# A change to a kernel

A Trainium2 kernel in raw Bass. Each change is traced through the code before it is run; then its result is given, and at the end why.

## The reference

~~~python
import numpy as np
import jax
import jax.numpy as jnp
def _softmax(x, axis=-1):
    return jax.nn.softmax(x, axis=axis)
def _gelu(x):
    return jax.nn.gelu(x, approximate=True)
def _silu(x):
    return jax.nn.silu(x)
def _sigmoid(x):
    return jax.nn.sigmoid(x)
def _layernorm(x, axis=-1, eps=1e-05):
    m = jnp.mean(x, axis=axis, keepdims=True)
    v = jnp.var(x, axis=axis, keepdims=True)
    return (x - m) / jnp.sqrt(v + eps)
def _scatter_add(tgt, idx, src, axis=0):
    return tgt.at[idx].add(src)
def _segment_sum(src, seg, n):
    return jax.ops.segment_sum(src, seg, n)
kernel_name = 'mk_rec_standalone_d1_rec_r8_078547'
def setup_inputs(seed: int=0):
    np.random.seed(seed)
    _w = jnp.asarray
    def _rec_inputs():
        import jax
        import jax.numpy as jnp
        _rk = jax.random.key(seed)
        r_inputs = -4.11716e-05 + 1 * jax.random.normal(jax.random.fold_in(_rk, 1), (2048, 64, 256), jnp.float32)
        return r_inputs
    r_inputs = _rec_inputs()
    def _L0_rec_setup():
        import jax, jax.numpy as jnp
        import numpy as np
        B, N, D = (1024, 64, 256)
        key = jax.random.key(seed)
        inputs = jax.random.normal(key, (B, N, D), dtype=jnp.float32)
        return {'inputs': inputs}
    _L0_rec_all = _L0_rec_setup()
    _L0_rec_in = {k: v for k, v in _L0_rec_all.items() if k in ()}
    del _L0_rec_all
    return {'r_inputs': r_inputs}
def reference(r_inputs):
    import jax
    import jax.numpy as jnp
    def _L0_rec_ref(inputs):
        import jax, jax.numpy as jnp
        import numpy as np
        B, N, D = (1024, 64, 256)
        Z = jnp.einsum('bnd,bmd->bnm', inputs, inputs)
        n = inputs.shape[1]
        li, lj = jnp.tril_indices(n, k=-1)
        return Z[:, li, lj]
    y = _L0_rec_ref(r_inputs)
    return y
_drawn_inputs = setup_inputs
def setup_inputs(seed=0):
    import zlib
    import numpy as np
    out = dict(_drawn_inputs(seed))
    spreads = {}
    factors = {}
    for name, (base, spread) in spreads.items():
        noise = np.random.default_rng([zlib.crc32(name.encode()), seed]).standard_normal(out[name].shape)
        drawn = base * np.exp(spread * noise) if base else spread * noise
        out[name] = jnp.asarray(drawn.astype(out[name].dtype))
    for name, factor in factors.items():
        out[name] = (out[name] * factor).astype(out[name].dtype)
    return out
~~~

## The kernel

This version passes the check below.

~~~python
from contextlib import ExitStack
import concourse.bass as bass
from concourse import mybir
F32 = mybir.dt.float32
PARTS = 128
HALF = PARTS // 2
BLOCK = 32
QUADRANTS = PARTS // BLOCK
SIDES = 2
def first_column(i):
    return i * (i - 1) // 2
def gram_lower_triangle(nc: bass.Bass, x: bass.AP, y: bass.AP):
    BATCHES, ROWS, DIM = x.shape
    PACKED = y.shape[1]
    JOINED = ROWS // BLOCK
    CHUNKS = DIM // BLOCK
    SLOTS = 2
    TILE = QUADRANTS * SIDES * SLOTS
    TILES = BATCHES // TILE
    PER_SIDE = QUADRANTS * SLOTS
    IN_RING = 8
    RING = 3
    BANKS = 4
    ARRAY_TILES = QUADRANTS * SIDES
    BEFORE_LOOP = TILES % RING
    LATE_CHUNK = CHUNKS - 2
    GROUP_TILES = 8
    GROUP = GROUP_TILES * TILE
    GROUPS = TILES // GROUP_TILES
    KEPT = GROUP // SIDES
    RUNS = KEPT // BLOCK
    PIECES = 4
    PIECE = ROWS // PIECES
    PIECE_LAG = GROUP_TILES + 2
    STORE_LAG = PIECE_LAG + 2 * PIECES + 2 + IN_RING
    x_pairs = x.rearrange("b (i r) d -> (b i) (r d)", r=JOINED)
    with ExitStack() as stack:
        def sbuf(name, shape):
            return stack.enter_context(nc.sbuf_tensor(name, shape, F32))
        def semaphore(name):
            return stack.enter_context(nc.semaphore(name))
        x_in = sbuf("x_in", [PARTS, IN_RING, SIDES * SLOTS, JOINED * DIM])
        x_turned = sbuf("x_turned", [PARTS, RING, SIDES * SLOTS, CHUNKS, ROWS])
        products = sbuf("products", [PARTS, 2, ROWS, KEPT])
        row_halves = sbuf("row_halves", [PARTS, ROWS, RUNS, BLOCK])
        packed_rows = sbuf("packed_rows", [PARTS, 2, RUNS, PACKED])
        banks = [stack.enter_context(nc.psum_tensor(f"slot_banks{s}", [PARTS, BANKS, 8, ROWS], F32))
                 for s in range(SLOTS)]
        loaded = [semaphore(f"loaded{k}") for k in range(IN_RING)]
        turned = [semaphore(f"turned{j}") for j in range(RING)]
        multiplied = [semaphore(f"slot_multiplied{s}") for s in range(SLOTS)]
        kept = [[semaphore(f"kept{j}_{s}") for s in range(SLOTS)] for j in range(RING)]
        rows_turned = semaphore("rows_turned")
        packed_home = semaphore("packed_home")
        packed_across = semaphore("packed_across")
        stored = [semaphore(f"stored{b}") for b in range(2)]
        block = stack.enter_context(nc.Block())
        turned_ahead = [RING if j >= BEFORE_LOOP else 0 for j in range(RING)]
        kept_ahead = [(turned_ahead[j], RING if j + 1 >= BEFORE_LOOP else 0) for j in range(RING)]
        def turned_value(t):
            return turned_ahead[t % RING] + (t // RING + 1) * RING
        def kept_value(t, slot):
            return kept_ahead[t % RING][slot] + (t // RING + 1) * RING
        @block.sync
        def _(sync):
            def load(t):
                k = t % IN_RING
                if t >= IN_RING:
                    sync.wait_ge(turned[(t - IN_RING) % RING], turned_value(t - IN_RING))
                sync.dma_start(x_in[:, k], x_pairs[t * TILE * BLOCK:(t + 1) * TILE * BLOCK].rearrange(
                    "(k p) e -> p k e", p=PARTS)).then_inc(loaded[k], 16)
            def store(group):
                buffer = group % 2
                sync.wait_ge(packed_home, (group + 1) * PIECES)
                sync.wait_ge(packed_across, (group + 1) * (PIECES // 2))
                for run in range(RUNS):
                    first = group * GROUP + run * BLOCK * SIDES
                    rows = y[first:first + BLOCK * SIDES].rearrange("(t s u) c -> s t u c", s=SIDES, u=PER_SIDE)
                    for side in range(SIDES):
                        sync.dma_start(rows[side], packed_rows[side * HALF:side * HALF + BLOCK, buffer, run]).then_inc(
                            stored[buffer], 16)
            for t in range(TILES):
                load(t)
                group, behind = divmod(t - STORE_LAG, GROUP_TILES)
                if group >= 0 and behind == 0:
                    store(group)
            for group in range((TILES - 1 - STORE_LAG) // GROUP_TILES + 1, GROUPS):
                store(group)
            for b in range(2):
                sync.wait_ge(stored[b], (GROUPS - b + 1) // 2 * SIDES * RUNS * 16)
        @block.gpsimd
        def _(pool):
            for j in range(RING):
                if turned_ahead[j]:
                    pool.sem_inc(turned[j], turned_ahead[j])
                for slot in range(SLOTS):
                    if kept_ahead[j][slot]:
                        pool.sem_inc(kept[j][slot], kept_ahead[j][slot])
            for group in range(GROUPS):
                buffer = group % 2
                if group >= 2:
                    pool.wait_ge(stored[buffer], group // 2 * SIDES * RUNS * 16)
                for piece in range(PIECES // 2, PIECES):
                    pool.wait_ge(rows_turned, group * PIECES + piece + 1)
                    for i in range(max(BLOCK + 1, piece * PIECE), (piece + 1) * PIECE):
                        for side in range(SIDES):
                            first = side * HALF
                            last = nc.gpsimd.tensor_copy(
                                packed_rows[first:first + BLOCK, buffer, :,
                                            first_column(i) + BLOCK:first_column(i) + i],
                                row_halves[first + BLOCK:first + HALF, i, :, 0:i - BLOCK])
                    last.then_inc(packed_across, 1)
        @block.vector
        def _(dve):
            def turn(t):
                k, j = t % IN_RING, t % RING
                dve.wait_ge(loaded[k], (t // IN_RING + 1) * 16)
                if t >= RING:
                    dve.wait_ge(multiplied[SLOTS - 1], (t - RING + 1) * ARRAY_TILES)
                nc.vector.transpose(
                    x_turned[:, j].rearrange("p k c (i r) -> p k r c i", r=JOINED),
                    x_in[:, k].rearrange("p k (r c d) -> p k r c d", r=JOINED, c=CHUNKS)).then_inc(turned[j], RING)
            def turn_rows(group, piece):
                rows = slice(piece * PIECE, (piece + 1) * PIECE)
                if piece == 0:
                    last = (group + 1) * GROUP_TILES - 1
                    dve.wait_ge(kept[last % RING][SLOTS - 1], kept_value(last, SLOTS - 1))
                if group > 0:
                    dve.wait_ge(packed_home, (group - 1) * PIECES + piece + 1)
                    if piece >= PIECES // 2:
                        dve.wait_ge(packed_across, (group - 1) * (PIECES // 2) + piece - PIECES // 2 + 1)
                nc.vector.transpose(
                    row_halves[:, rows].rearrange("p i h j -> p (i h) j"),
                    products[:, group % 2, rows, :].rearrange("p i (h q) -> p (i h) q", q=BLOCK)).then_inc(
                    rows_turned, 1)
            for t in range(TILES):
                turn(t)
                group, behind = divmod(t - PIECE_LAG, GROUP_TILES)
                if group >= 0 and behind % 2 == 0:
                    turn_rows(group, behind // 2)
            for n in range((TILES - 1 - PIECE_LAG) // 2 + 1, GROUPS * PIECES):
                turn_rows(n // PIECES, n % PIECES)
        @block.tensor
        def _(pe):
            def multiply(j, step, first_of_all=False):
                pe.wait_ge(turned[j], step)
                for slot in range(SLOTS):
                    if slot > 0 and not first_of_all:
                        pe.wait_ge(kept[(j - 1) % RING][slot], step)
                    for c in range(CHUNKS):
                        if slot == SLOTS - 1 and c == LATE_CHUNK:
                            pe.wait_ge(kept[j][0], step)
                        for g in range(QUADRANTS):
                            for side in range(SIDES):
                                rows = x_turned[g * BLOCK:(g + 1) * BLOCK, j, side * SLOTS + slot, c, :]
                                done = nc.tensor.matmul(
                                    banks[slot][side * HALF:(side + 1) * HALF, g, 0, :], rows, rows,
                                    start=c == 0, stop=c == CHUNKS - 1)
                                if c == CHUNKS - 1:
                                    done.then_inc(multiplied[slot], 1)
            for t in range(BEFORE_LOOP):
                multiply(t, RING, first_of_all=t == 0)
            laps = TILES // RING
            with pe.Fori(2 * RING, (laps + 2) * RING, RING) as step:
                for n in range(RING):
                    multiply((BEFORE_LOOP + n) % RING, step)
        @block.scalar
        def _(act):
            def keep(t, slot):
                group, in_group = divmod(t, GROUP_TILES)
                if group >= 2 and in_group == 0 and slot == 0:
                    act.wait_ge(rows_turned, (group - 1) * PIECES)
                act.wait_ge(multiplied[slot], (t + 1) * ARRAY_TILES)
                first = in_group * PER_SIDE + slot * QUADRANTS
                nc.scalar.copy(products[:, group % 2, :, first:first + QUADRANTS],
                               banks[slot][:, :, 0, :].rearrange("p g i -> p i g")).then_inc(kept[t % RING][slot], RING)
            def pack(n, quarter):
                group, piece = divmod(n, PIECES)
                buffer = group % 2
                if piece == 0 and quarter == 0 and group >= 2:
                    act.wait_ge(stored[buffer], group // 2 * SIDES * RUNS * 16)
                if quarter == 0:
                    act.wait_ge(rows_turned, n + 1)
                first = piece * PIECE + quarter * (PIECE // 4)
                for i in range(max(1, first), first + PIECE // 4):
                    at = first_column(i)
                    if i < BLOCK:
                        last = nc.scalar.copy(packed_rows[:, buffer, :, at:at + i], row_halves[:, i, :, 0:i])
                    elif i % 2 == 0:
                        two = packed_rows[:, buffer, :, at:at + 2 * i].rearrange("p h (w c) -> p h w c", w=2)
                        last = nc.scalar.copy(two[:, :, :, 0:BLOCK],
                                              row_halves[:, i:i + 2].rearrange("p w h j -> p h w j"))
                if quarter == 3:
                    last.then_inc(packed_home, 1)
            behind = 0
            for t in range(TILES):
                for slot in range(SLOTS):
                    keep(t, slot)
                    if 2 * t + slot > 2 * PIECE_LAG:
                        pack(behind // 4, behind % 4)
                        behind += 1
            for n in range(behind, GROUPS * PIECES * 4):
                pack(n // 4, n % 4)
def kernel(r_inputs):
    import numpy as np
    from concourse import bacc
    from concourse.bass_utils import run_bass_kernel_spmd
    x = np.ascontiguousarray(r_inputs)
    batches, rows, _ = x.shape
    nc = bacc.Bacc("TRN2", target_bir_lowering=False, num_devices=1)
    x_dram = nc.dram_tensor("x_dram", x.shape, F32, kind="ExternalInput").ap()
    y_dram = nc.dram_tensor("y_dram", (batches, rows * (rows - 1) // 2), F32, kind="ExternalOutput").ap()
    gram_lower_triangle(nc, x_dram, y_dram)
    result = run_bass_kernel_spmd(nc, [{"x_dram": x}], core_ids=[0])
    return result.results[0]["y_dram"]
~~~

## The check

Each version is built for the chip and then run in the instruction-level simulator with its race detector on. The run must end, and the outputs must be finite and agree with the reference within bounds. A version can fail by a data race, a semaphore race, a deadlock, NaN or inf, wrong values, a read of memory that it has not written, or a refusal by the build. The simulator fills memory that was never written with NaN and refuses most reads of bytes that still belong to an earlier tile.

## Change 1, to the kernel above

~~~diff
--- before.py
+++ after.py
@@ -15,24 +15,32 @@
     JOINED = ROWS // BLOCK
     CHUNKS = DIM // BLOCK
     SLOTS = 2
-    TILE = QUADRANTS * SIDES * SLOTS
+    PER_SIDE = QUADRANTS * SLOTS
+    TILE = SIDES * PER_SIDE
     TILES = BATCHES // TILE
-    PER_SIDE = QUADRANTS * SLOTS
     IN_RING = 8
-    RING = 3
+    APART = range(2, 5)
+    ARRAY_TILES = QUADRANTS * SIDES
+    LAP = 3
+    LAPS = -(-TILES // LAP)
+    BLANK = LAPS * LAP - TILES
+    SETS = 2
+    SET_SLOTS = LAP * SLOTS // SETS
     BANKS = 4
-    ARRAY_TILES = QUADRANTS * SIDES
-    BEFORE_LOOP = TILES % RING
-    LATE_CHUNK = CHUNKS - 2
     GROUP_TILES = 8
+    GROUP_SLOTS = GROUP_TILES * SLOTS
     GROUP = GROUP_TILES * TILE
     GROUPS = TILES // GROUP_TILES
     KEPT = GROUP // SIDES
     RUNS = KEPT // BLOCK
+    KEPT_RING = 3
     PIECES = 4
+    LONG_PIECES = PIECES // 2
     PIECE = ROWS // PIECES
-    PIECE_LAG = GROUP_TILES + 2
-    STORE_LAG = PIECE_LAG + 2 * PIECES + 2 + IN_RING
+    PIECE_LAG = GROUP_TILES + 3
+    PACK_LAG = 2 * PIECE_LAG + 1
+    STORE_LAG = PIECE_LAG + 2 * PIECES + 3 + IN_RING
+    STORES = SIDES * 16
     x_pairs = x.rearrange("b (i r) d -> (b i) (r d)", r=JOINED)
     with ExitStack() as stack:
         def sbuf(name, shape):
@@ -40,167 +48,208 @@
         def semaphore(name):
             return stack.enter_context(nc.semaphore(name))
         x_in = sbuf("x_in", [PARTS, IN_RING, SIDES * SLOTS, JOINED * DIM])
-        x_turned = sbuf("x_turned", [PARTS, RING, SIDES * SLOTS, CHUNKS, ROWS])
-        products = sbuf("products", [PARTS, 2, ROWS, KEPT])
+        x_turned = sbuf("x_turned", [PARTS, LAP, SIDES * SLOTS, CHUNKS, ROWS])
+        products = sbuf("products", [PARTS, KEPT_RING, ROWS, KEPT])
         row_halves = sbuf("row_halves", [PARTS, ROWS, RUNS, BLOCK])
         packed_rows = sbuf("packed_rows", [PARTS, 2, RUNS, PACKED])
-        banks = [stack.enter_context(nc.psum_tensor(f"slot_banks{s}", [PARTS, BANKS, 8, ROWS], F32))
-                 for s in range(SLOTS)]
+        bank_sets = [stack.enter_context(nc.psum_tensor(f"bank_set{s}", [PARTS, BANKS, 8, ROWS], F32))
+                     for s in range(SETS)]
         loaded = [semaphore(f"loaded{k}") for k in range(IN_RING)]
-        turned = [semaphore(f"turned{j}") for j in range(RING)]
-        multiplied = [semaphore(f"slot_multiplied{s}") for s in range(SLOTS)]
-        kept = [[semaphore(f"kept{j}_{s}") for s in range(SLOTS)] for j in range(RING)]
+        turned = [semaphore(f"turned{j}") for j in range(LAP)]
+        kept = [semaphore(f"set_kept{s}") for s in range(SETS)]
+        tile_multiplied = [semaphore(f"tile_multiplied{j}") for j in range(LAP)]
+        half_multiplied = semaphore("half_multiplied")
         rows_turned = semaphore("rows_turned")
         packed_home = semaphore("packed_home")
         packed_across = semaphore("packed_across")
+        last_carried = semaphore("last_carried")
+        last_packed = semaphore("last_packed")
         stored = [semaphore(f"stored{b}") for b in range(2)]
         block = stack.enter_context(nc.Block())
-        turned_ahead = [RING if j >= BEFORE_LOOP else 0 for j in range(RING)]
-        kept_ahead = [(turned_ahead[j], RING if j + 1 >= BEFORE_LOOP else 0) for j in range(RING)]
-        def turned_value(t):
-            return turned_ahead[t % RING] + (t // RING + 1) * RING
-        def kept_value(t, slot):
-            return kept_ahead[t % RING][slot] + (t // RING + 1) * RING
+        def place(t):
+            return divmod(t + BLANK, LAP)
+        def piece_rows(piece):
+            return slice(ROWS - (piece + 1) * PIECE, ROWS - piece * PIECE)
+        def wait_packed_free(engine, group):
+            if group >= 2:
+                engine.wait_ge(stored[group % 2], group // 2 * STORES)
+        def pack_short(copy, group, i):
+            at = first_column(i)
+            return copy(packed_rows[:, group % 2, :, at:at + i], row_halves[:, i, :, 0:i])
+        def pack_long_pair(copy, group, i):
+            at = first_column(i)
+            two = packed_rows[:, group % 2, :, at:at + 2 * i].rearrange("p h (w c) -> p h w c", w=2)
+            return copy(two[:, :, :, 0:BLOCK], row_halves[:, i:i + 2].rearrange("p w h j -> p h w j"))
+        def carry_across(copy, group, i, side):
+            first, at = side * HALF, first_column(i)
+            return copy(packed_rows[first:first + BLOCK, group % 2, :, at + BLOCK:at + i],
+                        row_halves[first + BLOCK:first + HALF, i, :, 0:i - BLOCK])
         @block.sync
         def _(sync):
             def load(t):
                 k = t % IN_RING
                 if t >= IN_RING:
-                    sync.wait_ge(turned[(t - IN_RING) % RING], turned_value(t - IN_RING))
-                sync.dma_start(x_in[:, k], x_pairs[t * TILE * BLOCK:(t + 1) * TILE * BLOCK].rearrange(
-                    "(k p) e -> p k e", p=PARTS)).then_inc(loaded[k], 16)
-            def store(group):
-                buffer = group % 2
+                    lap, j = place(t - IN_RING)
+                    sync.wait_ge(turned[j], (lap + 1) * LAP)
+                elif t in APART:
+                    sync.wait_ge(loaded[t - 1], SIDES * 16)
+                group, in_group = divmod(t, GROUP_TILES)
+                for side in range(SIDES):
+                    first = (group * GROUP + side * KEPT + in_group * PER_SIDE) * BLOCK
+                    sync.dma_start(x_in[:, k, side * SLOTS:(side + 1) * SLOTS],
+                                   x_pairs[first:first + PER_SIDE * BLOCK].rearrange("(k p) e -> p k e", p=PARTS)
+                                   ).then_inc(loaded[k], 16)
+            def store(group, columns):
+                for side in range(SIDES):
+                    first = group * GROUP + side * KEPT
+                    sync.dma_start(y[first:first + KEPT, columns].rearrange("(h q) c -> q h c", q=BLOCK),
+                                   packed_rows[side * HALF:side * HALF + BLOCK, group % 2, :, columns]).then_inc(
+                        stored[group % 2], 16)
+            def store_whole(group):
                 sync.wait_ge(packed_home, (group + 1) * PIECES)
-                sync.wait_ge(packed_across, (group + 1) * (PIECES // 2))
-                for run in range(RUNS):
-                    first = group * GROUP + run * BLOCK * SIDES
-                    rows = y[first:first + BLOCK * SIDES].rearrange("(t s u) c -> s t u c", s=SIDES, u=PER_SIDE)
-                    for side in range(SIDES):
-                        sync.dma_start(rows[side], packed_rows[side * HALF:side * HALF + BLOCK, buffer, run]).then_inc(
-                            stored[buffer], 16)
+                sync.wait_ge(packed_across, (group + 1) * LONG_PIECES)
+                store(group, slice(0, PACKED))
             for t in range(TILES):
                 load(t)
                 group, behind = divmod(t - STORE_LAG, GROUP_TILES)
                 if group >= 0 and behind == 0:
-                    store(group)
-            for group in range((TILES - 1 - STORE_LAG) // GROUP_TILES + 1, GROUPS):
-                store(group)
+                    store_whole(group)
+            for group in range((TILES - 1 - STORE_LAG) // GROUP_TILES + 1, GROUPS - 1):
+                store_whole(group)
+            group, long_rows = GROUPS - 1, first_column(BLOCK)
+            sync.wait_ge(packed_home, group * PIECES + LONG_PIECES)
+            sync.wait_ge(packed_across, (group + 1) * LONG_PIECES)
+            sync.wait_ge(last_carried, 1)
+            store(group, slice(long_rows, PACKED))
+            sync.wait_ge(packed_home, GROUPS * PIECES - 1)
+            sync.wait_ge(last_packed, 1)
+            store(group, slice(0, long_rows))
             for b in range(2):
-                sync.wait_ge(stored[b], (GROUPS - b + 1) // 2 * SIDES * RUNS * 16)
+                groups = (GROUPS - b + 1) // 2
+                sync.wait_ge(stored[b], (groups + (1 if group % 2 == b else 0)) * STORES)
         @block.gpsimd
         def _(pool):
-            for j in range(RING):
-                if turned_ahead[j]:
-                    pool.sem_inc(turned[j], turned_ahead[j])
-                for slot in range(SLOTS):
-                    if kept_ahead[j][slot]:
-                        pool.sem_inc(kept[j][slot], kept_ahead[j][slot])
+            pool.sem_inc(kept[1], LAP)
             for group in range(GROUPS):
-                buffer = group % 2
-                if group >= 2:
-                    pool.wait_ge(stored[buffer], group // 2 * SIDES * RUNS * 16)
-                for piece in range(PIECES // 2, PIECES):
+                last_group = group == GROUPS - 1
+                wait_packed_free(pool, group)
+                for piece in range(LONG_PIECES):
                     pool.wait_ge(rows_turned, group * PIECES + piece + 1)
-                    for i in range(max(BLOCK + 1, piece * PIECE), (piece + 1) * PIECE):
-                        for side in range(SIDES):
-                            first = side * HALF
-                            last = nc.gpsimd.tensor_copy(
-                                packed_rows[first:first + BLOCK, buffer, :,
-                                            first_column(i) + BLOCK:first_column(i) + i],
-                                row_halves[first + BLOCK:first + HALF, i, :, 0:i - BLOCK])
+                    rows = piece_rows(piece)
+                    for i in range(max(BLOCK + 1, rows.start), rows.stop):
+                        for side in range(1 if last_group else SIDES):
+                            last = carry_across(nc.gpsimd.tensor_copy, group, i, side)
                     last.then_inc(packed_across, 1)
+            pool.wait_ge(rows_turned, GROUPS * PIECES)
+            rows = piece_rows(PIECES - 1)
+            for i in range(1, rows.stop):
+                last = pack_short(nc.gpsimd.tensor_copy, GROUPS - 1, i)
+            last.then_inc(last_packed, 1)
         @block.vector
         def _(dve):
             def turn(t):
-                k, j = t % IN_RING, t % RING
-                dve.wait_ge(loaded[k], (t // IN_RING + 1) * 16)
-                if t >= RING:
-                    dve.wait_ge(multiplied[SLOTS - 1], (t - RING + 1) * ARRAY_TILES)
+                k, (lap, j) = t % IN_RING, place(t)
+                dve.wait_ge(loaded[k], (t // IN_RING + 1) * (SIDES * 16))
+                if lap > 0:
+                    dve.wait_ge(tile_multiplied[j], lap * ARRAY_TILES)
                 nc.vector.transpose(
                     x_turned[:, j].rearrange("p k c (i r) -> p k r c i", r=JOINED),
-                    x_in[:, k].rearrange("p k (r c d) -> p k r c d", r=JOINED, c=CHUNKS)).then_inc(turned[j], RING)
-            def turn_rows(group, piece):
-                rows = slice(piece * PIECE, (piece + 1) * PIECE)
+                    x_in[:, k].rearrange("p k (r c d) -> p k r c d", r=JOINED, c=CHUNKS)).then_inc(turned[j], LAP)
+            def turn_rows(n):
+                group, piece = divmod(n, PIECES)
+                rows = piece_rows(piece)
                 if piece == 0:
-                    last = (group + 1) * GROUP_TILES - 1
-                    dve.wait_ge(kept[last % RING][SLOTS - 1], kept_value(last, SLOTS - 1))
+                    lap, s = divmod(((group + 1) * GROUP_SLOTS - 1 + BLANK * SLOTS) // SET_SLOTS, SETS)
+                    dve.wait_ge(kept[s], (lap + 1 + s) * LAP)
                 if group > 0:
-                    dve.wait_ge(packed_home, (group - 1) * PIECES + piece + 1)
-                    if piece >= PIECES // 2:
-                        dve.wait_ge(packed_across, (group - 1) * (PIECES // 2) + piece - PIECES // 2 + 1)
+                    dve.wait_ge(packed_home, n - PIECES + 1)
+                    if piece < LONG_PIECES:
+                        dve.wait_ge(packed_across, (group - 1) * LONG_PIECES + piece + 1)
                 nc.vector.transpose(
                     row_halves[:, rows].rearrange("p i h j -> p (i h) j"),
-                    products[:, group % 2, rows, :].rearrange("p i (h q) -> p (i h) q", q=BLOCK)).then_inc(
+                    products[:, group % KEPT_RING, rows, :].rearrange("p i (h q) -> p (i h) q", q=BLOCK)).then_inc(
                     rows_turned, 1)
+            for j in range(BLANK):
+                nc.vector.memset(x_turned[:, j], 0.0).then_inc(turned[j], LAP)
+            turned_rows = 0
             for t in range(TILES):
                 turn(t)
-                group, behind = divmod(t - PIECE_LAG, GROUP_TILES)
-                if group >= 0 and behind % 2 == 0:
-                    turn_rows(group, behind // 2)
-            for n in range((TILES - 1 - PIECE_LAG) // 2 + 1, GROUPS * PIECES):
-                turn_rows(n // PIECES, n % PIECES)
+                if t >= PIECE_LAG and (t - PIECE_LAG) % 2 == 0:
+                    turn_rows(turned_rows)
+                    turned_rows += 1
+            for n in range(turned_rows, GROUPS * PIECES):
+                turn_rows(n)
+            wait_packed_free(dve, GROUPS - 1)
+            dve.wait_ge(rows_turned, (GROUPS - 1) * PIECES + LONG_PIECES)
+            for i in range(BLOCK + 1, ROWS):
+                last = carry_across(nc.vector.tensor_copy, GROUPS - 1, i, 1)
+            last.then_inc(last_carried, 1)
         @block.tensor
         def _(pe):
-            def multiply(j, step, first_of_all=False):
+            def multiply(j, step):
                 pe.wait_ge(turned[j], step)
                 for slot in range(SLOTS):
-                    if slot > 0 and not first_of_all:
-                        pe.wait_ge(kept[(j - 1) % RING][slot], step)
+                    s, at = divmod(j * SLOTS + slot, SET_SLOTS)
+                    if s == 1 and at == 0:
+                        pe.wait_ge(kept[1], step)
                     for c in range(CHUNKS):
-                        if slot == SLOTS - 1 and c == LATE_CHUNK:
-                            pe.wait_ge(kept[j][0], step)
+                        if j == LAP - 1 and slot == SLOTS - 1 and c == CHUNKS - 2:
+                            pe.wait_ge(kept[0], step)
                         for g in range(QUADRANTS):
                             for side in range(SIDES):
                                 rows = x_turned[g * BLOCK:(g + 1) * BLOCK, j, side * SLOTS + slot, c, :]
                                 done = nc.tensor.matmul(
-                                    banks[slot][side * HALF:(side + 1) * HALF, g, 0, :], rows, rows,
+                                    bank_sets[s][side * HALF:(side + 1) * HALF, g, at, :], rows, rows,
                                     start=c == 0, stop=c == CHUNKS - 1)
                                 if c == CHUNKS - 1:
-                                    done.then_inc(multiplied[slot], 1)
-            for t in range(BEFORE_LOOP):
-                multiply(t, RING, first_of_all=t == 0)
-            laps = TILES // RING
-            with pe.Fori(2 * RING, (laps + 2) * RING, RING) as step:
-                for n in range(RING):
-                    multiply((BEFORE_LOOP + n) % RING, step)
+                                    if slot == SLOTS - 1:
+                                        done.then_inc(tile_multiplied[j], 1)
+                                    elif at == SET_SLOTS - 1:
+                                        done.then_inc(half_multiplied, 1)
+            with pe.Fori(LAP, (LAPS + 1) * LAP, LAP) as step:
+                for j in range(LAP):
+                    multiply(j, step)
         @block.scalar
         def _(act):
-            def keep(t, slot):
-                group, in_group = divmod(t, GROUP_TILES)
-                if group >= 2 and in_group == 0 and slot == 0:
-                    act.wait_ge(rows_turned, (group - 1) * PIECES)
-                act.wait_ge(multiplied[slot], (t + 1) * ARRAY_TILES)
-                first = in_group * PER_SIDE + slot * QUADRANTS
-                nc.scalar.copy(products[:, group % 2, :, first:first + QUADRANTS],
-                               banks[slot][:, :, 0, :].rearrange("p g i -> p i g")).then_inc(kept[t % RING][slot], RING)
-            def pack(n, quarter):
-                group, piece = divmod(n, PIECES)
-                buffer = group % 2
-                if piece == 0 and quarter == 0 and group >= 2:
-                    act.wait_ge(stored[buffer], group // 2 * SIDES * RUNS * 16)
+            def keep(lap, s):
+                act.wait_ge(half_multiplied if s == 0 else tile_multiplied[LAP - 1], (lap + 1) * ARRAY_TILES)
+                begin = (lap * SETS + s) * SET_SLOTS - BLANK * SLOTS
+                slot, end = max(0, begin), begin + SET_SLOTS
+                while slot < end:
+                    group, in_group = divmod(slot, GROUP_SLOTS)
+                    count = min(end - slot, GROUP_SLOTS - in_group)
+                    if group >= KEPT_RING and in_group == 0:
+                        act.wait_ge(rows_turned, (group - KEPT_RING + 1) * PIECES)
+                    last = nc.scalar.copy(
+                        products[:, group % KEPT_RING, :, in_group * QUADRANTS:(in_group + count) * QUADRANTS].rearrange(
+                            "p i (m g) -> p i m g", g=QUADRANTS),
+                        bank_sets[s][:, :, slot - begin:slot - begin + count, :].rearrange("p g m i -> p i m g"))
+                    slot += count
+                last.then_inc(kept[s], LAP)
+            def pack(n):
+                group, quarter = divmod(n, PIECES * 4)
+                piece, quarter = divmod(quarter, 4)
+                if piece == 0 and quarter == 0:
+                    wait_packed_free(act, group)
                 if quarter == 0:
-                    act.wait_ge(rows_turned, n + 1)
-                first = piece * PIECE + quarter * (PIECE // 4)
+                    act.wait_ge(rows_turned, group * PIECES + piece + 1)
+                first = piece_rows(piece).start + quarter * (PIECE // 4)
                 for i in range(max(1, first), first + PIECE // 4):
-                    at = first_column(i)
                     if i < BLOCK:
-                        last = nc.scalar.copy(packed_rows[:, buffer, :, at:at + i], row_halves[:, i, :, 0:i])
+                        last = pack_short(nc.scalar.copy, group, i)
                     elif i % 2 == 0:
-                        two = packed_rows[:, buffer, :, at:at + 2 * i].rearrange("p h (w c) -> p h w c", w=2)
-                        last = nc.scalar.copy(two[:, :, :, 0:BLOCK],
-                                              row_halves[:, i:i + 2].rearrange("p w h j -> p h w j"))
+                        last = pack_long_pair(nc.scalar.copy, group, i)
                 if quarter == 3:
                     last.then_inc(packed_home, 1)
-            behind = 0
-            for t in range(TILES):
-                for slot in range(SLOTS):
-                    keep(t, slot)
-                    if 2 * t + slot > 2 * PIECE_LAG:
-                        pack(behind // 4, behind % 4)
-                        behind += 1
-            for n in range(behind, GROUPS * PIECES * 4):
-                pack(n // 4, n % 4)
+            n = 0
+            for lap in range(LAPS):
+                for s in range(SETS):
+                    keep(lap, s)
+                    while n + PACK_LAG < (lap * SETS + s + 1) * SET_SLOTS - BLANK * SLOTS:
+                        pack(n)
+                        n += 1
+            for n in range(n, (GROUPS * PIECES - 1) * 4):
+                pack(n)
 def kernel(r_inputs):
     import numpy as np
     from concourse import bacc
~~~

### Trace

1. The hunks, in order.
- Constants: PER_SIDE 8, TILES 128, LAP 3, LAPS 43, BLANK 1, SET_SLOTS 3, GROUP_SLOTS 16, GROUPS 16, KEPT 64, PIECE_LAG 11, PACK_LAG 23, STORE_LAG 30, STORES 32.
- Buffers: `products` gets three slots; `bank_sets` replace `banks`; new semaphores `kept[2]`, `tile_multiplied[3]`, `half_multiplied`, `last_carried`, `last_packed`; `piece_rows` reverses the pieces.
- Sync: two DMAs a load and a store, a new batch order, group 15 stored in two parts.
- Pool: one advance of `kept[1]`; side 0 only in group 15; it packs rows 1 to 15 there.
- Vector: memset of `x_turned[:, 0]`, new waits, side 1 carries of group 15.
- Tensor: 43 laps, three slots per bank set.
- Scalar: `keep` per set; packs stop at 252.

2. Space. Per partition: 65536 + 24576 + 49152 + 16384 + 32256 = 187904 bytes, about 183.5 KiB. The Trainium skill ("SBUF — State Buffer") gives about 208 KiB usable. Each bank set is 4 × 2 KiB, eight banks together. Both fit.

3. Layout. Load t reads 256 rows of `x_pairs`, 32 per batch, so slot k, quadrant g holds batch `group*128 + side*64 + in_group*8 + 4k + g`. `keep` writes column 4 × (slot in group) + g, which is `in_group*8 + 4k + g`. The transpose puts column 32h + q on partition q, and the store maps `(h q)` from `first = group*GROUP + side*KEPT`. The two orders agree.

4. `loaded` and `turned`. Does a wait pass on half a load? `turn` waits `(t // IN_RING + 1) * 32`, the full count of both DMAs, and the next pair on that semaphore follows `turned`. `APART` waits 32 on loads 1 to 3, already issued. The memset brings `turned[0]` to 3, the first `step`, so lap 0 reads zeros that were written. t=0 is (lap 0, j 1). t=2 is (1, 0): it waits `tile_multiplied[0]` ≥ 8, which orders it after the memset through the tensor engine, and raises `turned[0]` to 6. Load 8 waits `turned[1]` ≥ 3. t=127 is (42, 2): wait 336, result 129, the last `step` of `Fori(3, 132, 3)`.

5. PSUM flags. Indices 0, 1, 2 go to set 0, indices 3, 4, 5 to set 1, at columns `at`. Does `start` at `at`=1 spoil `at`=0 in the same bank? The Trainium skill ("PSUM — Partial Sum Buffer") states that the first matmul clears bits, not data, and that matmuls start and complete in program order. The group at `at`=0 has issued all eight chunks by then and is never added to again in that lap. Each row tile g has its own bank; the sides use different quadrants.

6. PSUM against the scalar engine. `keep(lap, 0)` waits `half_multiplied` ≥ (lap+1)·8, raised only by index 2, the one slot 0 with `at == 2`. `keep(lap, 1)` waits `tile_multiplied[2]`, raised by index 5. Earlier indices finish first by step 5. Reuse of set 0: `pe.wait_ge(kept[0], step)` needs (lap+1)·3, reached by `keep(lap, 0)`, and stands before the next lap. Reuse of set 1: `kept[1]` ≥ `step` is 3 + 3·lap, the Pool advance plus `keep(lap-1, 1)`. In lap 0 only Pool's increment can meet it, since the scalar engine's first depends on matmuls behind that wait.

7. `keep` bounds. (0,0): begin −2, slot 0, count 1, source `2:3`, tile 0 slot 0. (2,1): begin 13, end 16, inside group 0. (5,0): begin 28. (5,1): begin 31, split 1 + 2 across groups 1 and 2, increment on the second copy. (42,1): 253 to 256. Group 3 first waits `rows_turned` ≥ 4, all of group 0, whose ring slot it takes.

8. `turn_rows`. Group 0: 17 // 3 = 5, lap 2, s 1, wait 12 = 3 + 9. Group 1: 33 // 3 = 11, lap 5, wait 21, `keep(5,1)`. Group 2: 49 // 3 = 16, lap 8, s 0, wait 27. Group 15: 257 // 3 = 85, wait 132 = 3 + 129. Earlier copies precede on the scalar engine's strict FIFO queue. Overwriting `row_halves` waits `packed_home` ≥ n − 3 and, for pieces 0 and 1 (rows 48–63, 32–47), the matching `packed_across`. Every reader of those rows is counted.

9. A cycle? `turn_rows(m)` follows `turn(11+2m)`. `pack(4m)` follows a keep ending at slot ≥ 4m+24, so tile 2m+11 is turned already. `turn_rows(m)` needs `pack(4m−13)`, issued after a keep reaching at most tile 2m+6, and a keep reaching at most tile 8g+8; both tiles are turned earlier. The wait in step 7 needs `turn(8g−7)`. `store_whole(g)` follows load 8g+30, which needs `turn(8g+22)`; its packs need tile 8g+20 at most. `pack(16(g+2))` and Pool's group g+2 wait on that store. The `turn_rows` before `turn(8g+22)` reach m = 4g+5 and need only group g's packs and carries. The last loop trip gives `pack(232)` needing m = 58, issued after `turn(127)`. No cycle forms.

10. Group 15. The loop stores groups 0 to 12, then 13 and 14 whole. The first part, columns 496 to 2015, waits `packed_home` ≥ 62 (both long pieces), `packed_across` ≥ 32 (side 0) and `last_carried` (side 1). The vector carries follow `vector.transpose` on the same engine, a read after write; `dve.wait_ge(rows_turned, 62)` closes it, and `stored[1]` ≥ 224 frees the buffer. Meanwhile row 31 writes columns 465 to 495, below the store. The second part waits `packed_home` ≥ 63, the total of 252 packs, and `last_packed`. Pool writes columns 0 to 119 after `rows_turned` ≥ 64 and its own `wait_packed_free`. Final waits: 8·32 = 256 and 9·32 = 288 = 7·32 + 64. Both are reached exactly.

11. Operands. Pool touches SBUF only. The memset is fp32 in SBUF. The new `keep` copy has three free dimensions and partitions from dim 0. The vector carry has one input, partitions 96–127, written to 64–95, whole quadrants; the Trainium skill ("VectorE: DVE Perf Modes") treats different start quadrants as a hazard for two SBUF inputs, and its model of held instructions tracks input and output quadrants separately. Whether the builder checks more, the Trainium skill does not say.

12. Weighing. No traced count, index or wait fails. The riskiest new access is the next lap's write into set 0 while its three slots are copied out, closed by `pe.wait_ge(kept[0], step)` at `c == CHUNKS - 2`; next is the early store of group 15, closed by `sync.wait_ge(last_carried, 1)` and the split at column 496. The remaining doubt is a refusal of the vector carry. The forecast is a pass.

Verdict before the run: it passes the check (chance of passing: 85 in 100).

### Result

The version failed with a data race.

~~~text
RaceCondition: Serialization hazard (Pool instruction with Q7 core 0 reading SBUF partitions 32-47 then Pool instruction with Q7 core 2 reading SBUF partitions 32-47): the earlier instruction is Pool instruction #965 and engine Pool is only synchronized with Pool instructions through #934 when the current instruction issues; two Q7 cores both reading, or both writing, the same 16 SBUF partitions at the same time can corrupt data and hang the Pool engine (seen on trn2 hardware). Make the Pool engine wait for the earlier instruction's completion before it issues the current one.
Earlier instruction:
I-1511 :  PL TensorCopy out=[dt.float32@packed_rows_set+5145:[[8064, 32], [2016, 2], [1, 15]]] in=[dt.float32@row_halves_set+134080:[[4096, 32], [32, 2], [1, 15]]]  update:S[packed_across]++1
Current instruction:
I-1513 :  PL TensorCopy wait:S[rows_turned]>=64 out=[dt.float32@packed_rows_set+4032:[[8064, 128], [2016, 2]]] in=[dt.float32@row_halves_set+64:[[4096, 128], [32, 2]]] 
~~~

## Trying a fix

The earlier instruction, carrying `packed_across`++, is group 15's last side 0 carry: row 47, 15 columns. Its `row_halves` operand starts at partition 32, so core 0 reads partitions 32-47. The current instruction is the first `pack_short` on Pool, row 1. Its operand starts at partition 0, so core 2 reads 32-47. The change's new row 1 to 15 loop puts the two layouts next to each other, and `pool.wait_ge(rows_turned, GROUPS * PIECES)` counts only Vector transposes. Queue order does not hold the cores together. Pool must wait for its own last carry before packing. That carry brings `packed_across` to 16 × 2 = 32, so one wait there covers every carry. The carries of both sides read and write with cores 0 and 1 on fixed partitions, so they need none.

~~~diff
--- before.py
+++ after.py
@@ -141,4 +141,5 @@
                             last = carry_across(nc.gpsimd.tensor_copy, group, i, side)
                     last.then_inc(packed_across, 1)
+            pool.wait_ge(packed_across, GROUPS * LONG_PIECES)
             pool.wait_ge(rows_turned, GROUPS * PIECES)
             rows = piece_rows(PIECES - 1)
~~~

The wait for 32 needs the last carry's completion, and earlier carries finish before it on each core, so no carry overlaps a full-width pack. All 32 increments come from Pool instructions already issued, so the wait cannot deadlock, and no later increment exists. No buffer or total changes. The 15 packs share one start partition and write columns 0 to 119, away from the early store. A fault hidden behind this stop, in the final stores or values, is the remaining risk; a pass is likely. Chance of passing: 92 in 100.

The patched version passed the check.

The run confirms that a wait for 32 on `packed_across` closes the race, and the forecast's doubt about the final stores and values did not come true; the patched version was not run on a chip. The patch cures the fault with a real ordering. It gives up only the overlap of the last carries with the first packs on Pool, and keeps the rest of the change.

## Why change 1 failed

The Trainium skill ("GPSIMD Engine Reference") states that consecutive Pool instructions are no barrier between Q7 cores: each core starts the next instruction when its own share is done. The message supplies the rest: two reads by different cores of the same 16 partitions already count as a hazard.

Before the change Pool ran only carries. For each side their start partitions were fixed, so every range of partitions kept one core.

On trn2, two Q7 cores both reading or both writing the same 16 partitions at once have been seen to corrupt data and hang the engine. Whether they meet depends on timing, and this version was not run on a chip.

The trace in hindsight. Step 10 stopped short at a sentence that is true but not enough: "Pool writes columns 0 to 119 after `rows_turned` ≥ 64 and its own `wait_packed_free`." It checked Pool's new copies against other engines only, and did not ask what separates them from the carries just before. Step 11 stopped at "Pool touches SBUF only."

The code showed the change of shape: `carry_across` reads `row_halves[first + BLOCK:first + HALF, ...]`, while `pack_short` reads `row_halves[:, i, :, 0:i]` on all 128 partitions. In the failing version Pool nowhere waits on `packed_across`. The vector engine does, but its last such wait, in `turn_rows(61)`, asks for 30 and so leaves out both pieces of group 15. Step 10 made this same-engine check for the vector carries and skipped it for Pool.

Step 3 has one wrong number: each of the two DMAs of load t reads 256 rows of `x_pairs`, so the load reads 512. The batch order derived there holds for each side. Step 12 placed the risk at the reuse of set 0 and at the early store of group 15, and the race was in neither. Its doubt, a refusal of the vector carry, did not arise: the patched version keeps that line and passes.

To carry over. When a change puts a Pool compute instruction behind earlier ones and different Q7 cores serve the same partitions in them, as in a 128-partition copy after a partition-shifting one, check that Pool waits for the earlier instructions to complete, on their own semaphore or through another engine that has waited on it, even where both only read the shared partitions.
